# The first layernorm's scale and shift rows go to DRAM through a TensorE transpose, with the load queue reordered around it

A Trainium2 kernel in raw Bass, reviewed for correctness before it was run.

## The reference

~~~python
import numpy as np
import jax
import jax.numpy as jnp
def _softmax(x, axis=-1):
    return jax.nn.softmax(x, axis=axis)
def _gelu(x):
    return jax.nn.gelu(x, approximate=True)
def _silu(x):
    return jax.nn.silu(x)
def _sigmoid(x):
    return jax.nn.sigmoid(x)
def _layernorm(x, axis=-1, eps=1e-05):
    m = jnp.mean(x, axis=axis, keepdims=True)
    v = jnp.var(x, axis=axis, keepdims=True)
    return (x - m) / jnp.sqrt(v + eps)
def _scatter_add(tgt, idx, src, axis=0):
    return tgt.at[idx].add(src)
def _segment_sum(src, seg, n):
    return jax.ops.segment_sum(src, seg, n)
kernel_name = 'mk_flamingo_gated_d1_seqx_r4_6d3a7f'
def setup_inputs(seed: int=0):
    np.random.seed(seed)
    _w = jnp.asarray
    def _rec_inputs():
        import jax
        import jax.numpy as jnp
        _rk = jax.random.key(seed)
        x = -0.0002928 + 1 * jax.random.normal(jax.random.fold_in(_rk, 1), (16, 128, 256), jnp.float32)
        _lenS = 128 - jax.random.randint(jax.random.fold_in(_rk, 7), (16,), 0, max(1, 128 // 4) + 1, jnp.int32)
        _lenS2 = 128 - jax.random.randint(jax.random.fold_in(_rk, 8), (16,), 0, max(1, 128 // 4) + 1, jnp.int32)
        _ctx_1024P = jax.random.normal(jax.random.fold_in(_rk, 11), (16, 16, 256), jnp.float32)
        _ctx_1024c = jax.random.dirichlet(jax.random.fold_in(_rk, 511), 0.3 * jnp.ones((16,), jnp.float32), (16, 128))
        _ctx_1024t = jnp.einsum('bsk,bkd->bsd', _ctx_1024c, _ctx_1024P)
        _ctx_1024t = _ctx_1024t * jax.lax.rsqrt(jnp.mean(jnp.square(_ctx_1024t)) + 1e-12) * 0.953939
        ctx_1024 = -1.39393e-06 + 0.999914 * (_ctx_1024t + 0.3 * jax.random.normal(jax.random.fold_in(_rk, 611), (16, 128, 256), jnp.float32))
        _g = jax.random.normal(jax.random.fold_in(_rk, 9001), (2, 1), jnp.float32)
        _g = jnp.sign(_g) * jnp.maximum(jnp.abs(_g), 1.0) + (_g == 0) * 1.0
        g_xattn = _g[0]
        g_ffn = _g[1]
        return (x, ctx_1024, g_xattn, g_ffn)
    x, ctx_1024, g_xattn, g_ffn = _rec_inputs()
    def _L0_xattn_setup():
        import jax, jax.numpy as jnp
        import numpy as np
        N_HEADS = 16
        D_MODEL = 256
        D_K = D_MODEL // N_HEADS
        key = jax.random.key(seed)
        ks = jax.random.split(key, 7)
        B, S = (2, 512)
        scale = 1.0 / np.sqrt(D_MODEL)
        return {'q': jax.random.normal(ks[0], (B, S, D_MODEL), dtype=jnp.float32), 'k': jax.random.normal(ks[1], (B, S, D_MODEL), dtype=jnp.float32), 'v': jax.random.normal(ks[2], (B, S, D_MODEL), dtype=jnp.float32), 'Wq': jax.random.normal(ks[3], (D_MODEL, D_MODEL), dtype=jnp.float32) * scale, 'Wk': jax.random.normal(ks[4], (D_MODEL, D_MODEL), dtype=jnp.float32) * scale, 'Wv': jax.random.normal(ks[5], (D_MODEL, D_MODEL), dtype=jnp.float32) * scale, 'Wo': jax.random.normal(ks[6], (D_MODEL, D_MODEL), dtype=jnp.float32) * scale}
    _L0_xattn_all = _L0_xattn_setup()
    _L0_xattn_in = {k: v for k, v in _L0_xattn_all.items() if k in ('Wq', 'Wk', 'Wv', 'Wo')}
    del _L0_xattn_all
    def _L0_ffn_setup():
        import jax, jax.numpy as jnp
        import numpy as np
        B, S, D_MODEL, D_HIDDEN = (4, 512, 256, 1024)
        def act_quant(x):
            scale = 127.0 / jnp.clip(jnp.max(jnp.abs(x), axis=-1, keepdims=True), 1e-05)
            return jnp.clip(jnp.round(x * scale), -128, 127) / scale
        def weight_quant(w):
            scale = 1.0 / jnp.clip(jnp.mean(jnp.abs(w)), 1e-05)
            return jnp.clip(jnp.round(w * scale), -1, 1) / scale
        def bit_linear(x, w):
            xq = x + jax.lax.stop_gradient(act_quant(x) - x)
            wq = w + jax.lax.stop_gradient(weight_quant(w) - w)
            return jnp.einsum('bsd,hd->bsh', xq, wq)
        def depthwise_conv1d(x_bcl, w, b):
            y = jax.lax.conv_general_dilated(x_bcl, w, window_strides=(1,), padding=[(1, 1)], dimension_numbers=('NCH', 'OIH', 'NCH'), feature_group_count=x_bcl.shape[1])
            return y + b[None, :, None]
        key = jax.random.key(seed)
        ks = jax.random.split(key, 5)
        lim1 = 1.0 / np.sqrt(D_MODEL)
        lim2 = 1.0 / np.sqrt(D_HIDDEN)
        limc = 1.0 / np.sqrt(3.0)
        return {'x': jax.random.normal(ks[0], (B, S, D_MODEL), dtype=jnp.float32), 'w1': jax.random.uniform(ks[1], (D_HIDDEN, D_MODEL), jnp.float32, -lim1, lim1), 'conv_w': jax.random.uniform(ks[2], (D_HIDDEN, 1, 3), jnp.float32, -limc, limc), 'conv_b': jax.random.uniform(ks[3], (D_HIDDEN,), jnp.float32, -limc, limc), 'w2': jax.random.uniform(ks[4], (D_MODEL, D_HIDDEN), jnp.float32, -lim2, lim2)}
    _L0_ffn_all = _L0_ffn_setup()
    _L0_ffn_in = {k: v for k, v in _L0_ffn_all.items() if k in ('w1', 'conv_w', 'conv_b', 'w2')}
    del _L0_ffn_all
    return {'x': x, 'ctx_1024': ctx_1024, 'g_xattn': g_xattn, 'g_ffn': g_ffn, 'L0_xattn_Wq': _L0_xattn_in['Wq'], 'L0_xattn_Wk': _L0_xattn_in['Wk'], 'L0_xattn_Wv': _L0_xattn_in['Wv'], 'L0_xattn_Wo': _L0_xattn_in['Wo'], 'L0_ffn_w1': _L0_ffn_in['w1'], 'L0_ffn_conv_w': _L0_ffn_in['conv_w'], 'L0_ffn_conv_b': _L0_ffn_in['conv_b'], 'L0_ffn_w2': _L0_ffn_in['w2']}
def reference(x, ctx_1024, g_xattn, g_ffn, L0_xattn_Wq, L0_xattn_Wk, L0_xattn_Wv, L0_xattn_Wo, L0_ffn_w1, L0_ffn_conv_w, L0_ffn_conv_b, L0_ffn_w2):
    import jax
    import jax.numpy as jnp
    def _L0_xattn_ref(q, k, v, Wq, Wk, Wv, Wo):
        import jax, jax.numpy as jnp
        import numpy as np
        N_HEADS = 16
        D_MODEL = 256
        D_K = D_MODEL // N_HEADS
        B, S, _ = q.shape
        def split_heads(x):
            return x.reshape(B, S, N_HEADS, D_K).transpose(0, 2, 1, 3)
        query = split_heads(q @ Wq.T)
        key_ = split_heads(k @ Wk.T)
        value = split_heads(v @ Wv.T)
        scores = jnp.einsum('bhqd,bhkd->bhqk', query, key_) / jnp.sqrt(jnp.asarray(D_K, dtype=query.dtype))
        attn_probs = jax.nn.softmax(scores, axis=-1)
        attn_out = jnp.einsum('bhqk,bhkd->bhqd', attn_probs, value)
        x = attn_out.transpose(0, 2, 1, 3).reshape(B, S, D_MODEL)
        return x @ Wo.T
    def _L0_ffn_ref(x, w1, conv_w, conv_b, w2):
        import jax, jax.numpy as jnp
        import numpy as np
        B, S, D_MODEL, D_HIDDEN = (4, 512, 256, 1024)
        def act_quant(x):
            scale = 127.0 / jnp.clip(jnp.max(jnp.abs(x), axis=-1, keepdims=True), 1e-05)
            return jnp.clip(jnp.round(x * scale), -128, 127) / scale
        def weight_quant(w):
            scale = 1.0 / jnp.clip(jnp.mean(jnp.abs(w)), 1e-05)
            return jnp.clip(jnp.round(w * scale), -1, 1) / scale
        def bit_linear(x, w):
            xq = x + jax.lax.stop_gradient(act_quant(x) - x)
            wq = w + jax.lax.stop_gradient(weight_quant(w) - w)
            return jnp.einsum('bsd,hd->bsh', xq, wq)
        def depthwise_conv1d(x_bcl, w, b):
            y = jax.lax.conv_general_dilated(x_bcl, w, window_strides=(1,), padding=[(1, 1)], dimension_numbers=('NCH', 'OIH', 'NCH'), feature_group_count=x_bcl.shape[1])
            return y + b[None, :, None]
        h = bit_linear(x, w1)
        h = depthwise_conv1d(h.transpose(0, 2, 1), conv_w, conv_b)
        h = h.transpose(0, 2, 1)
        h = jax.nn.silu(h)
        return bit_linear(h, w2)
    x = x + jnp.tanh(g_xattn[0]) * _L0_xattn_ref(_layernorm(x, axis=-1), ctx_1024, ctx_1024, L0_xattn_Wq, L0_xattn_Wk, L0_xattn_Wv, L0_xattn_Wo)
    x = x + jnp.tanh(g_ffn[0]) * _L0_ffn_ref(_layernorm(x, axis=-1), L0_ffn_w1, L0_ffn_conv_w, L0_ffn_conv_b, L0_ffn_w2)
    return x
_drawn_inputs = setup_inputs
def setup_inputs(seed=0):
    import zlib
    import numpy as np
    out = dict(_drawn_inputs(seed))
    spreads = {}
    factors = {}
    for name, (base, spread) in spreads.items():
        noise = np.random.default_rng([zlib.crc32(name.encode()), seed]).standard_normal(out[name].shape)
        drawn = base * np.exp(spread * noise) if base else spread * noise
        out[name] = jnp.asarray(drawn.astype(out[name].dtype))
    for name, factor in factors.items():
        out[name] = (out[name] * factor).astype(out[name].dtype)
    return out
~~~

## The kernel before

This version passed the check below.

Parts that the change does not touch are left out, as marked.

~~~python
from contextlib import ExitStack
import concourse.bass as bass
from concourse import mybir
F32 = mybir.dt.float32
F32R = mybir.dt.float32r
BF16 = mybir.dt.bfloat16
F16 = mybir.dt.float16
ALU = mybir.AluOpType
ACT = mybir.ActivationFunctionType
AX = mybir.AxisListType
P = 128
NB = 16
D = 256
KD = D // P
NH = 16
DH = D // NH
HID = 1024
NC_ = HID // P
NG = 4
GH = NH // NG
ROW = P // NG
NP = 2
PG = NG // NP
SB = 4
GT = SB * P
NGRP = NB // SB
NT = NC_ * NGRP
HB = 4
EPS_LN = 1e-5
EPS_Q = 1e-5
QMAX = 127.0
WARM = 10
CB = 4
VB = 3
PIECES = 4
ROUND = 12582912.0
ROUND16 = 1536.0
TILES = {s: [2 * (s - SB - 2), 2 * (s - SB - 2) + 1] for s in range(SB + 2, NB)}
SUMS_STEP = SB + 3
FIRST_LATE = 20
ON_GP = 20
BY_DMA = 4
XB = 3
BY_PE = 12
LAST = NB - SB
FOLDED = (NGRP - 1) * NC_
ZQ = 4
ZT = 4
def wait(eng, sem, value):
    if value > 0:
        eng.wait_ge(sem, value)
def seq(i):
    return 0 <= i < NB
def build(nc, x, xTd, ctxT, wqT, wkT, wvT, woT, w1T, w2T, cwb, gates, out):
    norm_dram = nc.dram_tensor("norm_dram", (2 * NB, P), F32, kind="Internal").ap()
    with ExitStack() as stack:
        def sb(name, shape, dt=F32):
            return stack.enter_context(nc.sbuf_tensor(name, shape, dt))
        def ps(name, cols):
            return stack.enter_context(nc.psum_tensor(name, [P, cols], F32))
        def sem(name):
            return stack.enter_context(nc.semaphore(name))
        ident = sb("ident", [P, P])
        ones = sb("ones", [P, P])
        head_mask = sb("head_mask", [P, 2])
# ... lines 66 to 77 left out
        ones16 = sb("ones16", [P, P], F16)
        shift16 = sb("shift16", [P, P], F16)
        ident_h = sb("ident_h", [P, P], F16)
        ident16 = sb("ident16", [P, P], BF16)
        conv = sb("conv", [P, 4 * NC_])
        gate_row = sb("gate_row", [1, 2])
        gate = sb("gate", [P, 2])
        abs_sum = sb("abs_sum", [P, 4])
        w_mean = sb("w_mean", [P, 2])
        w_scale = sb("w_scale", [P, 2])
        w_deq = sb("w_deq", [P, 2])
        cin = [sb(f"cin{i}", [P, KD * P]) for i in range(CB)]
        xres = sb("xres", [P, NB * D])
        stats1 = sb("stats1", [P, 6])
        mv1 = sb("mv1", [P, 2 * NB])
        var1 = sb("var1", [P, NB])
        mean_rstd1 = sb("mean_rstd1", [P, NB])
        norm_row = sb("norm_row", [P, 2 * NB])
        norm_bc = [sb(f"norm_bc{i}", [P, 2 * P]) for i in range(2)]
        xT = [sb(f"xT{i}", [P, KD * P]) for i in range(XB)]
        xn = [sb(f"xn{i}", [P, D]) for i in range(2)]
        xnT = sb("xnT", [P, KD * P])
        QT = [sb(f"QT{i}", [P, KD * P]) for i in range(2)]
        KT = [sb(f"KT{i}", [P, KD * 2 * P]) for i in range(3)]
        Qs = sb("Qs", [P, KD * 2 * P])
        V = [sb(f"V{i}", [P, NH * ROW]) for i in range(VB)]
        smax = sb("smax", [P, KD * P])
        prob = [sb(f"prob{i}", [P, PG * GH * P]) for i in range(NP)]
        U = sb("U", [P, GH * P])
        rden = sb("rden", [P, NH])
        att = sb("att", [P, D])
        attT = sb("attT", [P, KD * P])
        stats2 = sb("stats2", [P, 6])
        mv2 = sb("mv2", [P, 2])
        var2 = sb("var2", [P, 1])
        rstd2 = sb("rstd2", [P, 1])
        shift2 = sb("shift2", [P, 1])
# ... lines 115 to 138 left out
        ps_k, ps_v = ps_proj[:, 0:256], ps_proj[:, 256:512]
        ps_xT, ps_q = ps_proj[:, 512:768], ps_proj[:, 768:1024]
        ps_aT = ps_xT
        ps_maxT = ps_score[:, 0:KD * P]
        ps_uT = ps_av
        ps_o = ps_q
        ps_xqT = ps_h[:, 0:128].bitcast(BF16)
        ps_deq = ps_h[:, 256:384]
# ... lines 147 to 163 left out
            sem("scale_done"), sem("deq_done"))
        wq1_step, wq2_step, w1q_done, w2q_done = sem("wq1_step"), sem("wq2_step"), sem("w1q_done"), sem("w2q_done")
        hi_done, w1r_done, scaled_step = sem("hi_done"), sem("w1r_done"), sem("scaled_step")
        half_const, ident_h_done, sum2_ready, sum2_done = (
            sem("half_const"), sem("ident_h_done"), sem("sum2_ready"), sem("sum2_done"))
        st1_done, mv1_done, xn_done = sem("st1_done"), sem("mv1_done"), sem("xn_done")
        xT_ready, xT_done, k_ready, v_ready, k_done, v_done, q_ready, q_done = (
            sem("xT_ready"), sem("xT_done"), sem("k_ready"), sem("v_ready"), sem("k_done"), sem("v_done"), sem("q_ready"), sem("q_done"))
        max_ready, max_done, mT_ready, shift_done, score_ready, exp_done = (
            sem("max_ready"), sem("max_done"), sem("mT_ready"), sem("shift_done"), sem("score_ready"), sem("exp_done"))
        av_ready, U_done, uT_ready, rden_done, att_done, aT_ready, aT_done, o_ready = (
            sem("av_ready"), sem("U_done"), sem("uT_ready"), sem("rden_done"), sem("att_done"),
            sem("aT_ready"), sem("aT_done"), sem("o_ready"))
        x1_done, st2_done, mv2_done, var2_done, rstd2_done, xn2_done, amax_done, qstep_done, qrec_done, round_done = (
            sem("x1_done"), sem("st2_done"), sem("mv2_done"), sem("var2_done"), sem("rstd2_done"),
            sem("xn2_done"), sem("amax_done"), sem("qstep_done"), sem("qrec_done"), sem("round_done"))
        int_done, xq_ready, xq_done = sem("int_done"), sem("xq_ready"), sem("xq_done")
        ones_done, ident16_done, sh2_done = sem("ones_done"), sem("ident16_done"), sem("sh2_done")
        norm_step, norm_ready, rows_out = sem("norm_step"), sem("norm_ready"), sem("rows_out")
        xT_in = [sem(f"xT_in{i}") for i in range(XB)]
        bc_in = [sem(f"bc_in{i}") for i in range(2)]
        scaled_x = sem("scaled_x")
        h_ready, raw_done, scaled_gp, scaled_dve, tap1_done, tap0_done, conv_done, z_done = (
            sem("h_ready"), sem("raw_done"), sem("scaled_gp"), sem("scaled_dve"), sem("tap1_done"), sem("tap0_done"),
            sem("conv_done"), sem("z_done"))
        zT_ready, zmax_step, zs_done, zdeq_done, zq_done, f_ready, res_done = (
            sem("zT_ready"), sem("zmax_step"), sem("zs_done"), sem("zdeq_done"), sem("zq_done"),
            sem("f_ready"), sem("res_done"))
        zqT_in = [sem(f"zqT_in{i}") for i in range(ZT)]
        tap2_done, conv_gp = sem("tap2_done"), sem("conv_gp")
        zqT_ready, zqT_done = sem("zqT_ready"), sem("zqT_done")
        stored = sem("stored")
        block = stack.enter_context(nc.Block())
        def y_tile(T):
            G, c = divmod(T, NC_)
            return y[:, G * SB * HID:(G + 1) * SB * HID].rearrange("p (s c n) -> p c s n", s=SB, c=NC_)[:, c]
        def by_sequence(tile):
# ... lines 201 to 219 left out
        def gp_taps(T):
            return sum(tap_on_gp(t) for t in range(T + 1))
        def finished(eng, T):
            eng.wait_ge(conv_done, T + 1 - gp_taps(T))
            wait(eng, conv_gp, gp_taps(T))
        def tap_buffer(T):
            return by_sequence(tap[gp_taps(T) % 2][:, :])[:, :, 0:P - 1]
        @block.sync
        def _(sp):
            def load_x(i):
                sp.dma_start(xres[:, i * D:(i + 1) * D], x[i * P:(i + 1) * P, :]).then_inc(x_in[i], 16)
            def load_c(i):
                wait(sp, v_ready, i - CB + 1)
                sp.dma_start(cin[i % CB][:, :], ctxT[i * P:(i + 1) * P, :]).then_inc(c_in[i % CB], 16)
            tiled = "(k p) n -> p k n"
            def load_w(dst, src, k, done):
                sp.dma_start(dst[:, :].rearrange("p (k n) -> p k n", k=k), src.rearrange(tiled, p=P)).then_inc(done, 16)
            def load_xT(n):
                wait(sp, q_ready, n - XB + 1)
                sp.dma_start(xT[n % XB][:, :], xTd[n * P:(n + 1) * P, :]).then_inc(xT_in[n % XB], 16)
            def write_rows(first, last, ready):
                sp.wait_ge(norm_ready, ready)
                sp.dma_start(norm_dram[2 * first:2 * last, :].rearrange("r p -> p r"),
                             norm_row[:, 2 * first:2 * last],
                             allow_slow_non_contiguous=True).then_inc(rows_out, 16)
            def load_rows(n, batches):
                sp.wait_ge(rows_out, 16 * batches)
                wait(sp, xn_done, n - 1 if n >= BY_DMA + 2 else 0)
                sp.dma_start(norm_bc[n % 2][:, :],
                             norm_dram[2 * n:2 * n + 2, :].rearrange("r p -> (r p)").partition_broadcast(P)
                             ).then_inc(bc_in[n % 2], 16)
            load_c(0)
            load_w(wk, wkT, KD, wk_in)
            load_x(0)
            load_w(wv, wvT, KD, wv_in)
            load_w(wq, wqT, KD, wq_in)
            load_x(1)
            load_c(1)
            sp.dma_start(gate_row[:, :], gates).then_inc(gate_in, 16)
            load_x(2)
            load_x(3)
            load_c(2)
            load_x(4)
            load_x(5)
            load_c(3)
            load_w(w1f, w1T, KD, w1_in)
            load_x(6)
            load_x(7)
            load_w(wo, woT, KD, wo_in)
            for i in range(8, NB):
                load_x(i)
            sp.dma_start(conv[:, :], cwb).then_inc(small_in, 16)
            load_w(w2f, w2T, NC_, w2_in)
            for n in range(BY_DMA, BY_DMA + XB):
                load_xT(n)
            load_c(4)
            write_rows(4, 8, 4)
            load_rows(4, 1)
            load_rows(5, 1)
            load_c(5)
            load_c(6)
            write_rows(8, 14, 5)
            load_rows(6, 2)
            load_c(7)
            load_xT(7)
            load_rows(7, 2)
            for n in range(8, NB):
                load_c(n)
                load_xT(n)
                if n == 14:
                    write_rows(14, NB, 6)
                load_rows(n, 2 if n < 14 else 3)
            def turn_zq(v):
                sp.wait_ge(zq_done, v + 1)
                wait(sp, f_ready, v - ZT + 1)
                sp.dma_start_transpose(zqT[v % ZT][:, :].rearrange("p (c n) -> p c n", n=P),
                                       zq[v % ZQ][:, :]).then_inc(zqT_in[v % ZT], 16)
            def store(v):
                sp.wait_ge(res_done, v + 1)
                sp.dma_start(out[v * P:(v + 1) * P, :], xres[:, v * D:(v + 1) * D]).then_inc(stored, 16)
            turn_zq(0)
            turn_zq(1)
            turn_zq(2)
            turn_zq(3)
            store(0)
            store(1)
            turn_zq(4)
            turn_zq(5)
            turn_zq(6)
# ... lines 309 to 318 left out
            for v in range(7, NB):
                store(v)
            sp.wait_ge(stored, 16 * NB)
        @block.gpsimd
        def _(gp):
            gp.memset(ident[:, :], 0.0).then_inc(ident_zero, 1)
            gp.memset(minus_half[:, :], -0.5).then_inc(const_done, 1)
            gp.memset(ones16[:, :], 1.0).then_inc(half_const, 1)
            gp.memset(shift16[:, :], -ROUND16 / P).then_inc(half_const, 1)
            gp.wait_ge(ident_zero, 1)
            gp.affine_select(out=ident[:, :], in_=ident[:, :], compare_op=ALU.not_equal, fill=1.0, base=0,
                             pattern=[[-1, P]], channel_multiplier=1).then_inc(ident_done, 1)
            gp.wait_ge(const_done, 1)
            def norm_rows(first, last, batch):
                k = slice(first, last)
                mean, var = (mv1[:, :].rearrange("p (n e) -> p n e", e=2)[:, k, e] for e in range(2))
                rstd, shift = (norm_row[:, :].rearrange("p (n e) -> p n e", e=2)[:, k, e] for e in range(2))
                gp.wait_ge(mv1_done, last)
                gp.tensor_scalar(var1[:, k], var, EPS_LN, None, ALU.add).then_inc(norm_step, 1)
                gp.wait_ge(norm_step, 3 * batch + 1)
                gp.tensor_tensor(rstd, var1[:, k], minus_half[:, k], ALU.pow).then_inc(norm_step, 1)
                gp.wait_ge(norm_step, 3 * batch + 2)
                gp.tensor_tensor(mean_rstd1[:, k], mean, rstd, ALU.mult).then_inc(norm_step, 1)
                gp.wait_ge(norm_step, 3 * batch + 3)
                gp.tensor_scalar(shift, mean_rstd1[:, k], -1.0, 1.0, ALU.mult, ALU.mult).then_inc(norm_ready, 1)
            def norm1(i):
                if i < BY_DMA:
                    gp.wait_ge(norm_ready, min(i, 2) + 1)
                    wait(gp, xT_ready, i - 1)
                    gp.tensor_scalar(xn[i % 2][:, :], xres[:, i * D:(i + 1) * D], norm_row[:, 2 * i:2 * i + 1],
                                     norm_row[:, 2 * i + 1:2 * i + 2], ALU.mult, ALU.add).then_inc(xn_done, 1)
                    return
                x3 = xT[i % XB][:, :].rearrange("p (k n) -> p k n", n=P)
                rstd, shift = (norm_bc[i % 2][:, e * P:(e + 1) * P].unsqueeze(1).broadcast_to([P, KD, P]) for e in range(2))
                gp.wait_ge(xT_in[i % XB], 16 * ((i - BY_DMA) // XB + 1))
                gp.wait_ge(bc_in[i % 2], 16 * ((i - BY_DMA) // 2 + 1))
                gp.tensor_tensor(x3, x3, rstd, ALU.mult).then_inc(scaled_x, 1)
                gp.wait_ge(scaled_x, i - BY_DMA + 1)
                gp.tensor_tensor(x3, x3, shift, ALU.add).then_inc(xn_done, 1)
            def norm2(d):
# ... lines 359 to 379 left out
            def dequantise(T):
                G = T // NC_
# ... lines 382 to 469 left out
            output_scale(11)
            output_scale(12)
            quantise2(14)
            quantise2(15)
            output_scale(13)
            output_scale(14)
            output_scale(15)
        @block.tensor
        def _(pe):
            def keep_busy(count, bank):
                for i in range(count):
                    pe.matmul(bank[:, 0:P], ident[:, :], ident[:, :], start=True, stop=True)
            def x_transpose(n):
                pe.wait_ge(xn_done, n + 1)
                wait(pe, x1_done, n - 2)
                for t in range(KD):
                    mm = pe.transpose(ps_xT[:, t * P:(t + 1) * P], xn[n % 2][:, t * P:(t + 1) * P], ident[:, :])
                mm.then_inc(xT_ready, 1)
            def project_k(n):
                pe.wait_ge(c_in[n % CB], loaded(n))
                if n == 1:
                    pe.wait_ge(k_done, 1)
                else:
                    wait(pe, v_done, n)
                for t in range(KD):
                    for k in range(KD):
                        mm = pe.matmul(ps_k[:, t * P:(t + 1) * P], wk[:, k * D + t * P:k * D + (t + 1) * P],
                                       cin[n % CB][:, k * P:(k + 1) * P], start=(k == 0), stop=(k == KD - 1))
                mm.then_inc(k_ready, 1)
            def project_v(n):
                pe.wait_ge(k_done, max(n + 1, 2))
                if n == 1:
                    pe.wait_ge(v_done, 1)
                for k in range(KD):
                    mm = pe.matmul(ps_v, cin[n % CB][:, k * P:(k + 1) * P], wv[:, k * D:(k + 1) * D],
                                   start=(k == 0), stop=(k == KD - 1))
                mm.then_inc(v_ready, 1)
            def project_q(n):
                if n < BY_DMA:
                    pe.wait_ge(xT_done, n + 1)
                else:
                    pe.wait_ge(xn_done, n + 1)
                    pe.wait_ge(x1_done, n - 2)
                source = xnT if n < BY_DMA else xT[n % XB]
                for t in range(KD):
                    for k in range(KD):
                        mm = pe.matmul(ps_q[:, t * P:(t + 1) * P], wq[:, k * D + t * P:k * D + (t + 1) * P],
                                       source[:, k * P:(k + 1) * P], start=(k == 0), stop=(k == KD - 1))
                mm.then_inc(q_ready, 1)
            def max_transpose(b):
                pe.wait_ge(max_done, NP * (b + 1))
                for t in range(KD):
                    mm = pe.transpose(ps_maxT[:, t * P:(t + 1) * P], smax[:, t * P:(t + 1) * P], ident[:, :])
                mm.then_inc(mT_ready, 1)
            def row_stage(b, pair):
                n = b + 1
                if n == 0:
                    pe.wait_ge(k_done, 1)
                if pair == 0:
                    if seq(b):
                        pe.wait_ge(shift_done, b + 1)
                    if seq(n):
# ... lines 532 to 538 left out
                for j in range(GH):
                    if seq(b):
                        for i in range(PG):
                            g = PG * pair + i
                            rows = slice(g * ROW, (g + 1) * ROW)
                            mm = pe.matmul(ps_score[:, i * 512 + j * P:i * 512 + (j + 1) * P],
                                           KT[b % 3][rows, j * P:(j + 1) * P], Qs[rows, j * P:(j + 1) * P],
                                           start=True, stop=True)
                            if j == GH - 1:
                                mm.then_inc(score_ready, 1)
                    if seq(n) and j % 2 == 0:
                        t = j // 2
                        for i in range(PG):
                            g = PG * (1 - pair) + i
                            rows = slice(g * ROW, (g + 1) * ROW)
                            mm = pe.matmul(into[:, i * 512 + t * 2 * P:i * 512 + (t + 1) * 2 * P],
                                           QT[n % 2][rows, t * P:(t + 1) * P],
                                           KT[n % 3][rows, t * 2 * P:(t + 1) * 2 * P], start=True, stop=True)
                            if t == KD - 1:
                                mm.then_inc(max_ready, 1)
            def weigh(a):
                pe.wait_ge(exp_done, NP * (a + 1))
                for j in range(GH):
                    for g in range(NG):
                        h = GH * g + j
                        mm = pe.matmul(ps_av[g * ROW:(g + 1) * ROW, j * P:(j + 1) * P],
                                       V[a % VB][:, h * ROW:(h + 1) * ROW],
                                       prob[g // PG][:, (g % PG * GH + j) * P:(g % PG * GH + j + 1) * P],
                                       start=True, stop=True)
                        if j == GH - 1:
                            mm.then_inc(av_ready, 1)
            def unweighted_transpose(a):
                pe.wait_ge(U_done, a + 1)
                for j in range(GH):
                    mm = pe.transpose(ps_uT[:, j * P:(j + 1) * P], U[:, j * P:(j + 1) * P], ident[:, :])
                mm.then_inc(uT_ready, 1)
            def att_transpose(a):
                pe.wait_ge(att_done, a + 1)
                for t in range(KD):
                    mm = pe.transpose(ps_aT[:, t * P:(t + 1) * P], att[:, t * P:(t + 1) * P], ident[:, :])
                mm.then_inc(aT_ready, 1)
            def project_out(a):
# ... lines 581 to 585 left out
            def int_transpose(d, tiles_before):
                pe.wait_ge(int_done, d + 1)
                if d >= LAST:
                    pe.wait_ge(v_done, NB)
                    wait(pe, xq_done, 2 * d if d > LAST else 0)
                    for k in range(KD):
                        mm = pe.transpose(ps_xsT[:, k * P:(k + 1) * P], xs[:, k * P:(k + 1) * P], ident[:, :])
                    mm.then_inc(xq_ready, 1)
                    return
# ... lines 595 to 597 left out
                for k in range(KD):
                    pe.transpose(ps_xqT[:, k * P:(k + 1) * P], xq[:, k * P:(k + 1) * P], ident16[:, :])
                pe.transpose(ps_deq, qa[:, 1:2].broadcast_to([P, P]), ident[:, :]).then_inc(xq_ready, 1)
            def w2_column_sums():
                pe.wait_ge(w2q_done, PIECES)
# ... lines 603 to 611 left out
            def hidden(T, ints_before):
                G, c = divmod(T, NC_)
                if T >= FOLDED:
                    pe.wait_ge(w1r_done, 2)
                    pe.wait_ge(xq_done, 2 * NB)
                    pe.wait_ge(scaled_dve, dve_tiles(T))
                    pe.wait_ge(x1_done, NB)
                    if T >= FOLDED + 2:
                        pe.wait_ge(tap0_done, T - 1)
# ... lines 621 to 633 left out
                    if T >= TILES[NB - 1][0]:
                        pe.wait_ge(scaled_dve, dve_tiles(T))
                for k in range(KD):
                    mm = pe.matmul(ps_h[:, :], w1q[:, k * HID + c * P:k * HID + (c + 1) * P],
                                   xqT[:, k * LAST * P + G * GT:k * LAST * P + (G + 1) * GT],
                                   start=(k == 0), stop=(k == KD - 1))
                mm.then_inc(h_ready, 1)
            def step(s, between=lambda: None):
                b, n, a, d = s, s + 1, s - 1, s - 2
                tiles = TILES.get(s, ())
                if seq(d):
                    project_out(d)
                if seq(n):
                    project_v(n)
                if seq(a):
                    weigh(a)
                if n < BY_DMA:
                    x_transpose(n)
                max_transpose(b)
                if s == SUMS_STEP:
                    w2_column_sums()
                elif seq(d - 1):
                    int_transpose(d - 1, min(tiles, default=0))
                if seq(n):
                    project_q(n)
                if s == SUMS_STEP:
                    int_transpose(d - 1, min(tiles))
                if seq(a):
                    unweighted_transpose(a)
                between()
                for T in tiles[0:1]:
                    hidden(T, s - 2)
                row_stage(b, 0)
                for T in tiles[1:2]:
                    hidden(T, s - 2)
                if seq(a):
                    att_transpose(a)
# ... lines 671 to 676 left out
            def last_step():
                b, a, d = NB - 1, NB - 2, NB - 3
                T, U_ = TILES[b]
# ... lines 680 to 690 left out
            def y_transpose(v):
# ... lines 692 to 697 left out
                for c in range(NC_):
                    mm = pe.transpose(ps_z[v % 2][:, c * P:(c + 1) * P],
                                      y[:, v * HID + c * P:v * HID + (c + 1) * P], ident[:, :])
                mm.then_inc(zT_ready, 1)
            pe.wait_ge(ident_done, 1)
# ... lines 703 to 725 left out
            pe.wait_ge(ones_done, 1)
            pe.matmul(ps_setup[:, 0:2], ones[0:1, :], gate_row[:, :], start=True, stop=True).then_inc(gate_ready, 1)
            step(1)
            pe.wait_ge(wo_in, 16)
# ... lines 730 to 749 left out
            def project_down(v):
# ... lines 751 to 759 left out
                for c in range(NC_):
                    pe.matmul(ps_f[v % 2], zqT[v % ZT][:, c * P:(c + 1) * P], w2q[:, c * D:(c + 1) * D],
                              start=(c == 0), stop=False)
                pe.matmul(ps_f[v % 2], shift16[:, :], w2sum[:, :], start=False, stop=True).then_inc(f_ready, 1)
            def zq_transpose(v):
                pe.wait_ge(zq_done, v + 1)
# ... lines 766 to 780 left out
            y_transpose(2)
            pe.wait_ge(x1_done, NB - 1)
            att_transpose(NB - 1)
            y_transpose(3)
# ... lines 785 to 817 left out
            y_transpose(15)
            project_down(9)
            zq_transpose(12)
            project_down(10)
            zq_transpose(13)
            project_down(11)
            project_down(12)
            zq_transpose(14)
            project_down(13)
            zq_transpose(15)
            project_down(14)
            project_down(15)
        @block.scalar
        def _(act):
            def x_copy(n):
                act.wait_ge(xT_ready, n + 1)
                wait(act, q_ready, n)
                act.activation(xnT[:, :], ps_xT, ACT.Copy).then_inc(xT_done, 1)
            def k_copy(n):
                act.wait_ge(k_ready, n + 1)
                wait(act, score_ready, PG * NP * (n - 2))
                wait(act, max_ready, PG * NP * (n - 2))
                for e in range(2):
                    ac = act.activation(KT[n % 3][:, :].rearrange("p (t e k) -> p t e k", t=KD, e=2)[:, :, e, :],
                                        ps_k.rearrange("p (t k) -> p t k", t=KD), ACT.Identity,
                                        bias=shift_row[:, e:e + 1], scale=head_mask[:, e:e + 1])
                ac.then_inc(k_done, 1)
            def v_copy(n):
                act.wait_ge(v_ready, n + 1)
                wait(act, av_ready, NG * (n - VB + 1))
                act.activation(V[n % VB][:, :].rearrange("p (h w) -> p h w", w=ROW)[:, :, 0:DH],
                               ps_v.rearrange("p (h w) -> p h w", w=DH), ACT.Copy).then_inc(v_done, 1)
            def q_copy(n):
                act.wait_ge(q_ready, n + 1)
                wait(act, shift_done, n - 1)
                act.activation(QT[n % 2][:, :], ps_q, ACT.Copy).then_inc(q_done, 1)
            def exponent(b, pair):
                act.wait_ge(score_ready, PG * (NP * b + pair + 1))
                wait(act, av_ready, NG * b)
                act.activation(prob[pair][:, :], ps_score[:, :], ACT.Exp, scale=DH ** -0.5).then_inc(exp_done, 1)
            def u_copy(a):
                act.wait_ge(av_ready, NG * (a + 1))
                wait(act, uT_ready, a)
                act.activation(U[:, :], ps_av[:, :], ACT.Copy).then_inc(U_done, 1)
            def att_copy(a):
                act.wait_ge(aT_ready, a + 1)
                wait(act, o_ready, a)
                act.activation(attT[:, :], ps_aT, ACT.Copy).then_inc(aT_done, 1)
            def int_copy(d):
                act.wait_ge(xq_ready, d + 1)
                if d >= LAST:
                    act.activation(last_half(xsT_hi, d), ps_xsT.rearrange("p (k n) -> p k n", n=P),
                                   ACT.Copy).then_inc(hi_done, 1)
                    return
                act.activation(xqT[:, :].rearrange("p (k n) -> p k n", n=LAST * P)[:, :, d * P:(d + 1) * P],
                               ps_xqT.rearrange("p (k n) -> p k n", n=P), ACT.Copy).then_inc(xq_done, 1)
                act.activation(deq[:, d * P:(d + 1) * P], ps_deq, ACT.Identity,
                               scale=w_mean[:, 0:1]).then_inc(xq_done, 1)
            def raw_copy(T):
                act.wait_ge(h_ready, T + 1)
                wait(act, scaled_gp, gp_tiles(T))
                act.activation(raw[:, :], ps_h[:, :], ACT.Copy).then_inc(raw_done, 1)
            def middle_tap(T):
                c = T % NC_
# ... lines 882 to 894 left out
            def outer_product(T):
# ... lines 896 to 902 left out
                wait(act, conv_gp, gp_taps(T) - 2)
                act.activation(tap_buffer(T), h3[:, :, 1:P], ACT.Copy,
                               scale=conv[:, 4 * c + 2:4 * c + 3]).then_inc(tap2_done, 1)
            def w2_sums_copy():
                act.wait_ge(sum2_ready, 1)
                act.activation(w2sum[:, :], ps_w2sum, ACT.Copy).then_inc(sum2_done, 1)
            def step(s, extra=lambda: None):
                b, n, a, d = s, s + 1, s - 1, s - 2
                tiles = TILES.get(s, ())
                last = TILES.get(s - 1, ())
                if seq(a):
                    exponent(a, 1)
                extra()
                for T in last:
                    middle_tap(T)
                if seq(n):
                    v_copy(n)
                if n < BY_DMA:
                    x_copy(n)
                if seq(a):
                    u_copy(a)
                if s == SUMS_STEP:
                    w2_sums_copy()
                if seq(d - 1):
                    int_copy(d - 1)
                if seq(n):
                    q_copy(n)
                for T in tiles[0:1]:
                    raw_copy(T)
                for T in last[1:2]:
                    if tap_on_gp(T):
                        outer_product(T)
                exponent(b, 0)
                if seq(a):
                    att_copy(a)
                if seq(n + 1):
                    k_copy(n + 1)
            def last_step():
# ... lines 941 to 974 left out
            def first_weights(k):
                def half():
                    act.wait_ge(w1q_done, PIECES)
                    act.activation(w1r[:, k * HID:(k + 1) * HID], w1q[:, k * HID:(k + 1) * HID],
                                   ACT.Copy).then_inc(w1r_done, 1)
                return half
            step(1, weight_sum(0, 0))
# ... lines 982 to 996 left out
            def quantised_copy(v):
                act.wait_ge(zqT_ready, v - BY_PE + 1)
                act.wait_ge(f_ready, v - ZT + 1)
                act.activation(zqT[v % ZT][:, :].bitcast(F32), ps_zq, ACT.Copy).then_inc(zqT_done, 1)
            act.activation(scratch[:, :], ones[:, 0:1], ACT.Silu)
            act.wait_ge(w2q_done, PIECES)
# ... lines 1003 to 1053 left out
        def _(dve):
# ... lines 1055 to 1086 left out
            def residual1(a):
                dve.wait_ge(o_ready, a + 1)
                dve.scalar_tensor_tensor(at(a), ps_o, gate[:, 0:1], at(a), ALU.mult, ALU.add).then_inc(x1_done, 1)
                dve.wait_ge(x1_done, a + 1)
                wait(dve, mv2_done, a)
                dve.bn_stats(stats2[:, :], at(a)).then_inc(st2_done, 1)
# ... lines 1093 to 1095 left out
            def quantise1(d):
                dve.wait_ge(xn2_done, d + 1)
                dve.tensor_reduce(qa[:, 0:1], xn2[:, :], AX.X, ALU.max,
                                  apply_absolute_value=True).then_inc(amax_done, 1)
                dve.wait_ge(amax_done, d + 1)
                wait(dve, xq_ready, d)
# ... lines 1102 to 1104 left out
            def dequantise(T):
                G = T // NC_
# ... lines 1107 to 1143 left out
            def step(s, extra=lambda k: None):
                b, n, a, d = s, s + 1, s - 1, s - 2
                tiles, last = TILES.get(s, ()), TILES.get(s - 1, ())
                if seq(b):
                    row_max(b, 0)
                if seq(d):
                    residual1(d)
                for T in last[0:1]:
                    outer_taps(T)
                extra(0)
                shift_q(b)
                for T in last[1:2]:
                    outer_taps(T)
                if seq(a):
# ... lines 1158 to 1178 left out
            dve.wait_ge(ident_done, 1)
            halves = ident[:, :].rearrange("p (g e d) -> p e g d", e=2, d=DH)
            for e in range(2):
                dve.tensor_reduce(head_mask[:, e:e + 1], halves[:, 1 - e], AX.XY, ALU.add)
                dve.tensor_reduce(shift_row[:, e:e + 1], halves[:, e, :, 0], AX.X, ALU.add, negate=True)
                first = dve.tensor_reduce(max_row[:, e:e + 1], halves[:, e, :, 0], AX.X, ALU.add)
            first.then_inc(mask_done, 1)
            for i in range(VB):
                dve.memset(V[i][:, :].rearrange("p (h w) -> p h w", w=ROW)[:, :, DH + 1:ROW], 0.0)
# ... lines 1188 to 1191 left out
            norm_stats1(1)
            dve.tensor_copy(ident16[:, :], ident[:, :]).then_inc(ident16_done, 1)
            dve.tensor_copy(ident_h[:, :], ident[:, :]).then_inc(ident_h_done, 1)
            dve.wait_ge(max_zero, 1)
            stats_of(2, 3)
# ... lines 1197 to 1200 left out
            def weight_scale(i):
# ... lines 1202 to 1206 left out
                if i == 1:
                    dve.tensor_scalar(w_deq[:, 0:1], w_mean[:, 1:2], gate[:, 1:2], None, ALU.mult).then_inc(deq_done, 1)
            def pieces(first, *weight, scale=None):
                def part(k):
                    ternary(first + k, *weight)
# ... lines 1212 to 1231 left out
            def token_scale(v):
                m = zmax[:, 4 * v:4 * v + 4]
                dve.wait_ge(z_done, v + 1)
                dve.tensor_reduce(m[:, 0:1], z[v], AX.X, ALU.max,
                                  apply_absolute_value=True).then_inc(zmax_step, 1)
                dve.wait_ge(zmax_step, 2 * v + 1)
                dve.tensor_scalar(m[:, 1:2], m[:, 0:1], EPS_Q, 1.0 / QMAX, ALU.max, ALU.mult).then_inc(zmax_step, 1)
# ... lines 1239 to 1303 left out
def kernel(x, ctx_1024, g_xattn, g_ffn, L0_xattn_Wq, L0_xattn_Wk, L0_xattn_Wv, L0_xattn_Wo,
# ... lines 1305 to 1329 left out
    aps = [nc.dram_tensor(k, v.shape, F32, kind="ExternalInput").ap() for k, v in arrays.items()]
    out = nc.dram_tensor("out", (NB * P, D), F32, kind="ExternalOutput").ap()
# ... lines 1332 to 1335 left out
~~~

## The change

The per-token rstd and shift of the first layernorm used to be written to DRAM by an element-by-element transposing DMA. Here TensorE transposes each batch of `norm_row` columns into the idle `ps_q` region, ScalarE copies the result to a new SBUF tile `rows`, and SP stores it with contiguous rows. The three batches are placed at steps 2, 4 and 10 through the table `ROWS`. Context and `xT` loads are issued earlier, so the broadcast loads wait only for the batch they need.

~~~diff
--- before.py
+++ after.py
@@ -40,8 +40,9 @@
 FIRST_LATE = 20
 ON_GP = 20
 BY_DMA = 4
 XB = 3
+ROWS = {2: (4, 8), 4: (8, 14), 10: (14, 16)}
 BY_PE = 12
 LAST = NB - SB
 FOLDED = (NGRP - 1) * NC_
 ZQ = 4
@@ -92,8 +93,9 @@
         mv1 = sb("mv1", [P, 2 * NB])
         var1 = sb("var1", [P, NB])
         mean_rstd1 = sb("mean_rstd1", [P, NB])
         norm_row = sb("norm_row", [P, 2 * NB])
+        rows = sb("rows", [P, P])
         norm_bc = [sb(f"norm_bc{i}", [P, 2 * P]) for i in range(2)]
         xT = [sb(f"xT{i}", [P, KD * P]) for i in range(XB)]
         xn = [sb(f"xn{i}", [P, D]) for i in range(2)]
         xnT = sb("xnT", [P, KD * P])
@@ -178,9 +180,10 @@
             sem("x1_done"), sem("st2_done"), sem("mv2_done"), sem("var2_done"), sem("rstd2_done"),
             sem("xn2_done"), sem("amax_done"), sem("qstep_done"), sem("qrec_done"), sem("round_done"))
         int_done, xq_ready, xq_done = sem("int_done"), sem("xq_ready"), sem("xq_done")
         ones_done, ident16_done, sh2_done = sem("ones_done"), sem("ident16_done"), sem("sh2_done")
-        norm_step, norm_ready, rows_out = sem("norm_step"), sem("norm_ready"), sem("rows_out")
+        norm_step, norm_ready, rows_ready, rows_done, rows_out = (
+            sem("norm_step"), sem("norm_ready"), sem("rows_ready"), sem("rows_done"), sem("rows_out"))
         xT_in = [sem(f"xT_in{i}") for i in range(XB)]
         bc_in = [sem(f"bc_in{i}") for i in range(2)]
         scaled_x = sem("scaled_x")
         h_ready, raw_done, scaled_gp, scaled_dve, tap1_done, tap0_done, conv_done, z_done = (
@@ -234,15 +237,14 @@
             tiled = "(k p) n -> p k n"
             def load_w(dst, src, k, done):
                 sp.dma_start(dst[:, :].rearrange("p (k n) -> p k n", k=k), src.rearrange(tiled, p=P)).then_inc(done, 16)
             def load_xT(n):
-                wait(sp, q_ready, n - XB + 1)
+                if n >= BY_DMA + XB:
+                    sp.wait_ge(q_ready, n - XB + 1)
                 sp.dma_start(xT[n % XB][:, :], xTd[n * P:(n + 1) * P, :]).then_inc(xT_in[n % XB], 16)
-            def write_rows(first, last, ready):
-                sp.wait_ge(norm_ready, ready)
-                sp.dma_start(norm_dram[2 * first:2 * last, :].rearrange("r p -> p r"),
-                             norm_row[:, 2 * first:2 * last],
-                             allow_slow_non_contiguous=True).then_inc(rows_out, 16)
+            def write_rows(first, last, batches):
+                sp.wait_ge(rows_done, batches)
+                sp.dma_start(norm_dram[2 * first:2 * last, :], rows[0:2 * (last - first), :]).then_inc(rows_out, 16)
             def load_rows(n, batches):
                 sp.wait_ge(rows_out, 16 * batches)
                 wait(sp, xn_done, n - 1 if n >= BY_DMA + 2 else 0)
                 sp.dma_start(norm_bc[n % 2][:, :],
@@ -271,24 +273,25 @@
             sp.dma_start(conv[:, :], cwb).then_inc(small_in, 16)
             load_w(w2f, w2T, NC_, w2_in)
             for n in range(BY_DMA, BY_DMA + XB):
                 load_xT(n)
-            load_c(4)
-            write_rows(4, 8, 4)
+            for i in range(4, 8):
+                load_c(i)
+            write_rows(4, 8, 1)
             load_rows(4, 1)
             load_rows(5, 1)
-            load_c(5)
-            load_c(6)
-            write_rows(8, 14, 5)
-            load_rows(6, 2)
-            load_c(7)
+            load_c(8)
+            load_rows(6, 1)
             load_xT(7)
-            load_rows(7, 2)
+            load_rows(7, 1)
             for n in range(8, NB):
-                load_c(n)
+                if n + 1 < NB:
+                    load_c(n + 1)
                 load_xT(n)
+                if n == 8:
+                    write_rows(8, 14, 2)
                 if n == 14:
-                    write_rows(14, NB, 6)
+                    write_rows(14, NB, 3)
                 load_rows(n, 2 if n < 14 else 3)
             def turn_zq(v):
                 sp.wait_ge(zq_done, v + 1)
                 wait(sp, f_ready, v - ZT + 1)
@@ -484,8 +487,16 @@
                 wait(pe, x1_done, n - 2)
                 for t in range(KD):
                     mm = pe.transpose(ps_xT[:, t * P:(t + 1) * P], xn[n % 2][:, t * P:(t + 1) * P], ident[:, :])
                 mm.then_inc(xT_ready, 1)
+            def rows_transpose(s):
+                first, last = ROWS[s]
+                batch = list(ROWS).index(s)
+                pe.wait_ge(norm_ready, batch + 4)
+                pe.wait_ge(x1_done, s - 1)
+                wait(pe, rows_out, 16 * batch)
+                pe.transpose(ps_q[0:2 * (last - first), 0:P], norm_row[:, 2 * first:2 * last],
+                             ident[:, :]).then_inc(rows_ready, 1)
             def project_k(n):
                 pe.wait_ge(c_in[n % CB], loaded(n))
                 if n == 1:
                     pe.wait_ge(k_done, 1)
@@ -509,8 +520,10 @@
                     pe.wait_ge(xT_done, n + 1)
                 else:
                     pe.wait_ge(xn_done, n + 1)
                     pe.wait_ge(x1_done, n - 2)
+                if n - 1 in ROWS:
+                    pe.wait_ge(rows_done, list(ROWS).index(n - 1) + 1)
                 source = xnT if n < BY_DMA else xT[n % XB]
                 for t in range(KD):
                     for k in range(KD):
                         mm = pe.matmul(ps_q[:, t * P:(t + 1) * P], wq[:, k * D + t * P:k * D + (t + 1) * P],
@@ -648,8 +661,10 @@
                 if seq(a):
                     weigh(a)
                 if n < BY_DMA:
                     x_transpose(n)
+                if s in ROWS:
+                    rows_transpose(s)
                 max_transpose(b)
                 if s == SUMS_STEP:
                     w2_column_sums()
                 elif seq(d - 1):
@@ -832,8 +847,12 @@
             def x_copy(n):
                 act.wait_ge(xT_ready, n + 1)
                 wait(act, q_ready, n)
                 act.activation(xnT[:, :], ps_xT, ACT.Copy).then_inc(xT_done, 1)
+            def rows_copy(s):
+                first, last = ROWS[s]
+                act.wait_ge(rows_ready, list(ROWS).index(s) + 1)
+                act.activation(rows[0:2 * (last - first), :], ps_q[0:2 * (last - first), 0:P], ACT.Copy).then_inc(rows_done, 1)
             def k_copy(n):
                 act.wait_ge(k_ready, n + 1)
                 wait(act, score_ready, PG * NP * (n - 2))
                 wait(act, max_ready, PG * NP * (n - 2))
@@ -918,8 +937,10 @@
                 if seq(n):
                     v_copy(n)
                 if n < BY_DMA:
                     x_copy(n)
+                if s in ROWS:
+                    rows_copy(s)
                 if seq(a):
                     u_copy(a)
                 if s == SUMS_STEP:
                     w2_sums_copy()
~~~

## The check

The check is the build for the chip, then a run in the instruction-level simulator with its race detector on. The run must end, and the outputs must be finite and agree with the reference within bounds. The ways it can end:

A. it passes
B. a data race: two accesses to the same memory (SBUF, PSUM or DRAM) that nothing orders, a PSUM bank conflict among them
C. a semaphore race: a wait that different increments can meet, or an increment or clear that is not ordered with a wait and can change what the wait sees
D. deadlock or hang: instructions wait on each other for ever, whether the build finds the cycle, the simulator stops, or the run times out
E. NaN or inf turns up in an output or on the way
F. wrong values: finite, but they differ from the reference by more than the check allows
G. a read of memory that was never written or still holds another tile's data, or an access out of bounds
H. the build refuses the kernel: no space, an operand or instruction that the hardware rules do not allow, or a check of the builder such as low-precision accumulation
I. the chip stops the program with an error

## The review, before the run

**Batch numbering and layout.** The waits in `norm1` and the old `write_rows` calls imply batches (0,1), (1,2), (2,4), (4,8), (8,14), (14,16). `norm_ready >= batch + 4` therefore gives 4, 5, 6, which is right. Column `2n+e` of `norm_row` becomes row `2n+e-2*first` of `rows` and lands in DRAM row `2n+e`, which is what `load_rows` reads. The shapes are [8|12|4, 128] from partition 0, all fp32 with an fp32 identity. Safe.

**`rows` reuse.** ACT writes it and SP's DMA reads it. PE waits `rows_out, 16 * batch` before the next transpose, and `rows_ready` carries that order to ACT. Safe.

**`rows_out` counts.** The three stores give 16, 32 and 48. `load_rows` waits for 16 (n=4..7), 32 (n=8..13) and 48 (n=14, 15). Each store is issued after a wait on the previous total, so no wait can be met by a mixture of increments. Safe.

**SP queue order.**
- `load_c(7)` needs `v_ready` 4, which is `project_v(3)` in step 2, ahead of the transpose there.
- `write_rows(8,14,2)` follows `load_c(9)` (`v_ready` 6) and `load_xT(8)` (`q_ready` 6). Both come from step 4, and `load_rows(8, 2)`, which serves `project_q(8)` in step 7, is the first to need `rows_out` 32.
- `write_rows(14,16,3)` follows `v_ready` 12 and `q_ready` 12, both from step 10, and `norm1(14)` is needed only in step 13.
- Removing the `q_ready` wait for n=4..6 is harmless because those `xT` buffers are fresh.

No cycle is visible here.

**gp/DVE order behind `norm_ready`.** PE now blocks in steps 2, 4 and 10 on gp batches whose place in the gp and DVE programs is not shown. If DVE took those statistics after `shift_q(b)` of the same step, PE would never reach `max_transpose(b)` and the kernel would hang. The old code already needed batch 5 before `norm1(6)`, which makes steps 2 and 4 plausible. Step 10 is less certain.

**`ps_q` itself.** `project_out(s-2)` writes it and `residual1(s-2)` reads it; `pe.wait_ge(x1_done, s - 1)` covers that. `project_q(s+1)` overwrites it only after `rows_done`. Same-byte ordering is right.

**The rest of that bank.** `ps_xT` is `ps_proj[:, 512:768]` and `ps_q` is `ps_proj[:, 768:1024]`. Together they are columns 512–1023, which is 512 fp32 or one 2 KiB bank. The Trainium skill's PSUM page says two engines on the same bank and quadrant collide even at disjoint columns. The existing code respects this: `x_transpose` waits for `x1_done, n - 2` although it writes only `ps_xT`, and `project_q` for n<4 waits for `xT_done`.

In step 2, n=3 is below `BY_DMA`, so PE runs `x_transpose(3)` and then goes straight to `rows_transpose(2)`. When `x_transpose(3)` finishes, `xT_ready` releases ACT's `x_copy(3)`, which reads `ps_xT` on all 128 partitions. `rows_transpose(2)` writes partitions 0–7 of the same bank, in quadrant 0. Its waits are:
- `norm_ready >= 4`, which comes from gp;
- `x1_done >= 1`, already met by `x_transpose(3)`;
- `rows_out >= 0`, which the `wait` helper drops.

None of these follows `x_copy(3)`. The copy's own signal is `xT_done` 4, and PE first waits for that in `project_q(3)`, later in the step. ACT's next instruction after `x_copy(3)` is `rows_copy(2)`, which itself waits for this transpose, so no later ACT signal can supply the order. The PE write and the ACT read of one bank are unordered.

Steps 4 and 10 have n=5 and n=11, so no `x_transpose` runs and the bank is quiet there.

**Other checks.** `rows` adds 512 bytes per partition and two semaphores are added. The local `rows = slice(...)` in `row_stage` does not shadow the tile in `rows_copy` or `write_rows`. The numerics are unchanged, since the transpose only moves values.

Least trust: `rows_transpose(2)` directly behind `x_transpose(3)`, with no wait on `xT_done`.

Chances: A 15%, B 67%, C 2%, D 11%, E 1%, F 1%, G 1%, H 2%, I 0%.

Forecast: B

## The result

The version failed with a data race.

~~~text
PsumBankConflict: PSUM bank conflict (core 0): Activation READ(ps_proj) and the earlier PE WRITE(ps_proj) both use PSUM bank 5, partitions 0-31, and nothing orders them: the earlier instruction is PE instruction #163 and engine Activation is only synchronized with PE instructions through #162. Two engines may not access one 2048-byte PSUM bank within the same 32-partition quadrant at the same time, reads included and whether or not their bytes overlap (here partitions 0-7 on PE and 0-127 on Activation): the bank is one single-ported RAM per partition and the hardware does not arbitrate. On trn2 the NEFF runs to completion and NRT reports TRAINIUM_NC_ERROR_TYPE_PSUM_COLLISION (NRT_EXEC_COMPLETED_WITH_ERR, code 1004), a colliding read can return corrupted data and a colliding Activation or DVE write is mostly dropped; measured for every pairing of a PE write, an Activation read or write and a DVE read or write in one block, clean across quadrants and across banks. Order the two with a semaphore wait, or put them on different banks. (neuron-cc's scheduler fences such pairs, in a pass concourse does not run; Tile serializes the accesses to each PSUM bank.)
Prior Instruction I-986 :  PE Matmult wait:S[x1_done]>=1 out=[dt.float32@ps_proj_set+768:[[1024, 8], [1, 128]]] in=[dt.float32@ident_set:[[128, 128], [1, 128]], dt.float32@norm_row_set+8:[[32, 128], [1, 8]]] start_tensor_calc=True stop_tensor_calc=True is_transpose=True tile_size=(128, 32) tile_position=(0, 0)  update:S[rows_ready]++1
Current Instruction I-2729 : ACT Activation wait:S[q_ready]>=3 out=[dt.float32@xnT_set:[[256, 128], [1, 256]]] in=[dt.float32@ps_proj_set+512:[[1024, 128], [1, 256]], 0, 1, 0] func=ActivationFunctionType.Copy  update:S[xT_done]++1
~~~

## The repair

A later version passed the same check. Against the failing version:

~~~diff
--- before.py
+++ after.py
@@ -930,18 +930,20 @@
                 tiles = TILES.get(s, ())
                 last = TILES.get(s - 1, ())
                 if seq(a):
                     exponent(a, 1)
                 extra()
                 for T in last:
                     middle_tap(T)
                 if seq(n):
                     v_copy(n)
+                if s in ROWS:
+                    act.wait_ge(rows_ready, list(ROWS).index(s) + 1)
                 if n < BY_DMA:
                     x_copy(n)
                 if s in ROWS:
                     rows_copy(s)
                 if seq(a):
                     u_copy(a)
                 if s == SUMS_STEP:
                     w2_sums_copy()
                 if seq(d - 1):
~~~

## Why

**The fault.** The fault is the place of `rows_transpose(s)` on PE, directly behind `x_transpose(n)`, with no order against the ScalarE copy that the latter releases.

The two PSUM areas share a bank. `ps_xT, ps_q = ps_proj[:, 512:768], ps_proj[:, 768:1024]` are columns 512 to 1023 of one tensor. That is 512 fp32, or 2048 bytes, which the tool calls bank 5. Their bytes do not overlap, but the check works on bank and 32-partition quadrant.

**The instructions.** The PE output starts at `ps_proj_set+768` with 8 partitions, and its input starts at `norm_row_set+8`. With `2 * first` equal to 8, `first` is 4, and `2 * (last - first)` equal to 8 gives `last` 8. That is `ROWS[2]`, so the write is `rows_transpose(2)`.

The ScalarE instruction writes `xnT` from `ps_proj_set+512` and waits for `q_ready` 3. In `x_copy(n)` that wait is `wait(act, q_ready, n)`, so it is `x_copy(3)`.

**The order of events in step 2, where n = 3.**
- PE runs `x_transpose(3)`, whose last transpose raises `xT_ready` to 4.
- PE goes on to `rows_transpose(2)`. It waits for `norm_ready` 4 and for `x1_done` 1, which `x_transpose(3)` had already awaited. `wait(pe, rows_out, 16 * batch)` is dropped because the value is 0.
- ScalarE reaches `x_copy(3)`. It waits for `xT_ready` 4 and `q_ready` 3. The second belongs to `project_q(2)`, earlier in PE's program.

Neither side waits for the other. ScalarE is ordered after PE's program up to `x_transpose(3)` and no further, which agrees with "only synchronized with PE instructions through #162" while the write is #163. The copy reads partitions 0-127 and the transpose writes 0-7, so they meet in the first quadrant. `project_q(3)` does wait for `xT_done` 4, but it comes later in PE's program and cannot order an earlier write.

Steps 4 and 10 have n = 5 and 11. Neither is below `BY_DMA`, so no `x_transpose` or `x_copy` runs there.

**The repair.** `act.wait_ge(rows_ready, list(ROWS).index(s) + 1)` now stands before `x_copy(n)`. In step 2 it waits for `rows_ready` 1, which `rows_transpose(2)` raises when it completes. The copy therefore starts after the write.

From there, by the lines shown, ScalarE's two copies are the accesses to the bank until `project_q(3)`, which waits for `xT_done` 4 and `rows_done` 1. The other PE work between, `max_transpose(2)`, writes `ps_score`. This is a real cure: it creates the missing order. It adds no cycle here: no wait in the lines shown makes `rows_transpose(2)` follow `x_copy(3)`, and the version with the new line runs to its end.

In steps 4 and 10 the new line only repeats the wait already in `rows_copy`. The waits on `x1_done`, `rows_done` and `rows_out`, the `rows` tile and the reordered SP loads have nothing to do with the fault, and the repair leaves them alone.

**Not settled.** The opposite order, a PE wait for `xT_done` 4 before `rows_transpose(2)`, would also close the pair by the lines shown; it is not run. The message shows one conflicting pair and gives no timing, so it does not show that the two accesses overlapped in time. The passing later version shows that no other fault of this change was left for the check to find.

## On a chip

It could do harm on a chip: the Trainium skill's PSUM page reports that a PE write and a ScalarE read of one bank and quadrant at the same time raise `PSUM_COLLISION`, end the run with status 1004, and mostly corrupt the read, even at disjoint columns. Here that could put wrong values into `xnT` for sequence 3. Whether the two meet in time depends on when `norm_ready` reaches 4 and when ScalarE arrives at `x_copy(3)`, which nothing shown measures.

## The review in hindsight

The review was right, and named both instructions that the tool reported.

Two steps decided it. The first was to leave the bytes, where "Same-byte ordering is right", and count the bank: columns 512–1023 are one 2 KiB bank holding both `ps_xT` and `ps_q`. The second was to take the one step where both transposes run, n = 3 in step 2, list the three waits of `rows_transpose(2)`, and see that "None of these follows `x_copy(3)`".

It also closed the way out through program order, since ScalarE's next instruction, `rows_copy(2)`, itself waits for the transpose. Its remaining worry, a hang through the statistics behind `norm_ready`, rested on lines left out and did not come about: the later version keeps those waits and passes.

## What to carry to other kernels

When new work borrows an idle part of a PSUM tensor, work out which 2 KiB bank it lies in and list every engine that touches any column of that bank, in the same step and in the neighbouring steps that another engine may still be in. A wait that protects the borrowed columns need not order a copy of the neighbouring columns. Check the trips where optional work also runs, such as the early steps here, because the later ones may be quiet. The order may be given from either engine: check that the wait is on a signal that is raised only once the first access has completed, that it stands before the second access in that engine's own program, and that it closes no cycle.
